# Rebalancing the feed-forward phase: weight rounding split between two engines, reordered TensorE schedule, and a two-part output step

A Trainium2 kernel in raw Bass, reviewed for correctness before it was run.

## The reference

~~~python
import numpy as np
import jax
import jax.numpy as jnp
def _softmax(x, axis=-1):
    return jax.nn.softmax(x, axis=axis)
def _gelu(x):
    return jax.nn.gelu(x, approximate=True)
def _silu(x):
    return jax.nn.silu(x)
def _sigmoid(x):
    return jax.nn.sigmoid(x)
def _layernorm(x, axis=-1, eps=1e-05):
    m = jnp.mean(x, axis=axis, keepdims=True)
    v = jnp.var(x, axis=axis, keepdims=True)
    return (x - m) / jnp.sqrt(v + eps)
def _scatter_add(tgt, idx, src, axis=0):
    return tgt.at[idx].add(src)
def _segment_sum(src, seg, n):
    return jax.ops.segment_sum(src, seg, n)
kernel_name = 'mk_xattn_ffn_d1_seqx_r4_c0eb26'
def setup_inputs(seed: int=0):
    np.random.seed(seed)
    _w = jnp.asarray
    def _rec_inputs():
        import jax
        import jax.numpy as jnp
        _rk = jax.random.key(seed)
        x = -0.0003929 + 0.9999 * jax.random.normal(jax.random.fold_in(_rk, 1), (8, 112, 512), jnp.float32)
        _lenS = 112 - jax.random.randint(jax.random.fold_in(_rk, 7), (8,), 0, max(1, 112 // 4) + 1, jnp.int32)
        _lenS2 = 375 - jax.random.randint(jax.random.fold_in(_rk, 8), (8,), 0, max(1, 375 // 4) + 1, jnp.int32)
        _ctx_1024P = jax.random.normal(jax.random.fold_in(_rk, 11), (8, 16, 256), jnp.float32)
        _ctx_1024c = jax.random.dirichlet(jax.random.fold_in(_rk, 511), 0.3 * jnp.ones((16,), jnp.float32), (8, 375))
        _ctx_1024t = jnp.einsum('bsk,bkd->bsd', _ctx_1024c, _ctx_1024P)
        _ctx_1024t = _ctx_1024t * jax.lax.rsqrt(jnp.mean(jnp.square(_ctx_1024t)) + 1e-12) * 0.953939
        ctx_1024 = 0.000227908 + 0.99994 * (_ctx_1024t + 0.3 * jax.random.normal(jax.random.fold_in(_rk, 611), (8, 375, 256), jnp.float32))
        return (x, ctx_1024)
    x, ctx_1024 = _rec_inputs()
    def _L0_xattn_setup():
        import jax, jax.numpy as jnp
        import numpy as np
        EPS = 1e-05
        def rmsnorm(x, g, eps=EPS):
            var = jnp.mean(jnp.square(x), axis=-1, keepdims=True)
            return x * jax.lax.rsqrt(var + eps) * g
        key = jax.random.key(seed)
        ks = jax.random.split(key, 8)
        B, Sq, Skv = (2, 1024, 128)
        dim, cdim, H, D = (512, 256, 16, 128)
        inner = H * D
        s = lambda f: 1.0 / np.sqrt(f)
        return {'hidden_states': jax.random.normal(ks[0], (B, Sq, dim), jnp.float32), 'encoder_hidden_states': jax.random.normal(ks[1], (B, Skv, cdim), jnp.float32), 'Wq': jax.random.normal(ks[2], (dim, inner), jnp.float32) * s(dim), 'Wk': jax.random.normal(ks[3], (cdim, inner), jnp.float32) * s(cdim), 'Wv': jax.random.normal(ks[4], (cdim, inner), jnp.float32) * s(cdim), 'Wo': jax.random.normal(ks[5], (inner, dim), jnp.float32) * s(inner), 'gq': jnp.ones((D,), jnp.float32), 'gk': jnp.ones((D,), jnp.float32)}
    _L0_xattn_all = _L0_xattn_setup()
    _L0_xattn_in = {k: v for k, v in _L0_xattn_all.items() if k in ('Wq', 'Wk', 'Wv', 'Wo', 'gq', 'gk')}
    del _L0_xattn_all
    def _L0_ffn_setup():
        import jax, jax.numpy as jnp
        import numpy as np
        Q = 127.0
        def _round_ste(v):
            return v + jax.lax.stop_gradient(jnp.round(v) - v)
        def quantize_rowwise(x):
            absmax = jnp.max(jnp.abs(x), axis=1, keepdims=True)
            q = jnp.clip(_round_ste(x * (Q / absmax)), -Q, Q)
            return (q, absmax)
        def quantize_global(w):
            absmax = jnp.max(jnp.abs(w))
            q = jnp.clip(_round_ste(w * (Q / absmax)), -Q, Q)
            return (q, absmax)
        def int8_matmul_dequant_bias(a_q, b_q_t, state_a, state_b, bias):
            acc = jnp.matmul(a_q, b_q_t)
            return acc * (state_a * state_b / (Q * Q)) + bias
        key = jax.random.key(seed)
        k1, k2, k3, k4, k5 = jax.random.split(key, 5)
        B, S, D, H = (4, 512, 512, 2048)
        x = jax.random.normal(k1, (B, S, D), dtype=jnp.float32)
        W1 = jax.random.normal(k2, (H, D), dtype=jnp.float32) * (1.0 / np.sqrt(D))
        B1 = jax.random.normal(k3, (H,), dtype=jnp.float32) * 0.02
        W2 = jax.random.normal(k4, (D, H), dtype=jnp.float32) * (1.0 / np.sqrt(H))
        B2 = jax.random.normal(k5, (D,), dtype=jnp.float32) * 0.02
        return {'x': x, 'W1': W1, 'B1': B1, 'W2': W2, 'B2': B2}
    _L0_ffn_all = _L0_ffn_setup()
    _L0_ffn_in = {k: v for k, v in _L0_ffn_all.items() if k in ('W1', 'B1', 'W2', 'B2')}
    del _L0_ffn_all
    return {'x': x, 'ctx_1024': ctx_1024, 'L0_xattn_Wq': _L0_xattn_in['Wq'], 'L0_xattn_Wk': _L0_xattn_in['Wk'], 'L0_xattn_Wv': _L0_xattn_in['Wv'], 'L0_xattn_Wo': _L0_xattn_in['Wo'], 'L0_xattn_gq': _L0_xattn_in['gq'], 'L0_xattn_gk': _L0_xattn_in['gk'], 'L0_ffn_W1': _L0_ffn_in['W1'], 'L0_ffn_B1': _L0_ffn_in['B1'], 'L0_ffn_W2': _L0_ffn_in['W2'], 'L0_ffn_B2': _L0_ffn_in['B2']}
def reference(x, ctx_1024, L0_xattn_Wq, L0_xattn_Wk, L0_xattn_Wv, L0_xattn_Wo, L0_xattn_gq, L0_xattn_gk, L0_ffn_W1, L0_ffn_B1, L0_ffn_W2, L0_ffn_B2):
    import jax
    import jax.numpy as jnp
    def _L0_xattn_ref(hidden_states, encoder_hidden_states, Wq, Wk, Wv, Wo, gq, gk):
        import jax, jax.numpy as jnp
        import numpy as np
        EPS = 1e-05
        def rmsnorm(x, g, eps=EPS):
            var = jnp.mean(jnp.square(x), axis=-1, keepdims=True)
            return x * jax.lax.rsqrt(var + eps) * g
        B, Sq, _ = hidden_states.shape
        Skv = encoder_hidden_states.shape[1]
        D = gq.shape[0]
        H = Wq.shape[1] // D
        scale = 1.0 / np.sqrt(D)
        q = (hidden_states @ Wq).reshape(B, Sq, H, D)
        k = (encoder_hidden_states @ Wk).reshape(B, Skv, H, D)
        v = (encoder_hidden_states @ Wv).reshape(B, Skv, H, D)
        q = rmsnorm(q, gq)
        k = rmsnorm(k, gk)
        scores = jnp.einsum('bqhd,bkhd->bhqk', q, k) * scale
        attn = jax.nn.softmax(scores, axis=-1)
        out = jnp.einsum('bhqk,bkhd->bqhd', attn, v)
        out = out.reshape(B, Sq, H * D)
        return out @ Wo
    def _L0_ffn_ref(x, W1, B1, W2, B2):
        import jax, jax.numpy as jnp
        import numpy as np
        Q = 127.0
        def _round_ste(v):
            return v + jax.lax.stop_gradient(jnp.round(v) - v)
        def quantize_rowwise(x):
            absmax = jnp.max(jnp.abs(x), axis=1, keepdims=True)
            q = jnp.clip(_round_ste(x * (Q / absmax)), -Q, Q)
            return (q, absmax)
        def quantize_global(w):
            absmax = jnp.max(jnp.abs(w))
            q = jnp.clip(_round_ste(w * (Q / absmax)), -Q, Q)
            return (q, absmax)
        def int8_matmul_dequant_bias(a_q, b_q_t, state_a, state_b, bias):
            acc = jnp.matmul(a_q, b_q_t)
            return acc * (state_a * state_b / (Q * Q)) + bias
        X1 = x.reshape(-1, x.shape[-1])
        X1_q, sX1 = quantize_rowwise(X1)
        W1_q, sW1 = quantize_global(W1)
        X2_pre = int8_matmul_dequant_bias(X1_q, W1_q.T, sX1, sW1, B1)
        X2 = jax.nn.gelu(X2_pre, approximate=True)
        X2_q, sX2 = quantize_rowwise(X2)
        W2_q, sW2 = quantize_global(W2)
        out = int8_matmul_dequant_bias(X2_q, W2_q.T, sX2, sW2, B2)
        return out.reshape(*x.shape[:-1], -1)
    x = x + _L0_xattn_ref(_layernorm(x, axis=-1), ctx_1024, L0_xattn_Wq, L0_xattn_Wk, L0_xattn_Wv, L0_xattn_Wo, L0_xattn_gq, L0_xattn_gk)
    x = x + _L0_ffn_ref(_layernorm(x, axis=-1), L0_ffn_W1, L0_ffn_B1, L0_ffn_W2, L0_ffn_B2)
    return x
_drawn_inputs = setup_inputs
def setup_inputs(seed=0):
    import zlib
    import numpy as np
    out = dict(_drawn_inputs(seed))
    spreads = {'L0_xattn_gq': (1.0, 0.2), 'L0_xattn_gk': (1.0, 0.2)}
    factors = {'L0_ffn_B2': 3.974}
    for name, (base, spread) in spreads.items():
        noise = np.random.default_rng([zlib.crc32(name.encode()), seed]).standard_normal(out[name].shape)
        drawn = base * np.exp(spread * noise) if base else spread * noise
        out[name] = jnp.asarray(drawn.astype(out[name].dtype))
    for name, factor in factors.items():
        out[name] = (out[name] * factor).astype(out[name].dtype)
    return out
~~~

## The kernel before

This version passed the check below.

Parts that the change does not touch are left out, as marked.

~~~python
from contextlib import ExitStack
import concourse.bass as bass
from concourse import mybir
from concourse.alu_op_type import AluOpType as ALU
ACT = mybir.ActivationFunctionType
AX = mybir.AxisListType
F32 = mybir.dt.float32
F32R = mybir.dt.float32r
BF16 = mybir.dt.bfloat16
P = 128
B, SQ, SKV = 8, 112, 375
D, CD, H, DH, F = 512, 256, 16, 128, 2048
TOK = B * SQ
NT = TOK // P
G = 2
NG = H // G
NB = 4
NI = NG * B // NB
HT = NB * SQ
KT, CT = D // P, CD // P
KC = 3
KP = SKV // KC
WCH = 2 * D * F // (P * 1024)
SK = SKV + 1
GROUPS = (range(0, 4), range(4, NT))
EPS = 1e-5
QMAX = 127.0
MAGIC = 1.5 * 2.0 ** 23
LN_EXP_TABLES = 6
PRODUCTS = ((0, 0), (0, 1), (1, 0))
def wait(eng, sem, value):
    if isinstance(value, int) and value <= 0:
        return
    eng.wait_ge(sem, value)
def settle(eng, sem):
    eng.sem_inc(sem, 1)
def steps(it):
    return [(it, b) for b in range(1, NB)] + [(it + 1, 0)]
def run(eng, step):
    step(0, 0)
    for it, b in steps(0):
# ... lines 42 to 45 left out
    for it, b in steps(NI - 1) + [(NI, 1), (NI, 2)]:
        step(it, b)
def by_halves(eng, step):
    step(0, 0, 0)
    for half in range(2):
# ... lines 51 to 63 left out
class Chain:
    def __init__(self, eng, sem):
        self.eng, self.sem, self.n = eng, sem, 0
    def __call__(self, ins):
        self.n += 1
        ins.then_inc(self.sem, 1)
        self.eng.wait_ge(self.sem, self.n)
def attention(nc, ctx, x, ctx_t, ctx_r, wq, wk, wv, wo, gq, gk, w12, shared):
    Y = shared.Y
    def sb(name, shape, dt=F32):
        return ctx.enter_context(nc.sbuf_tensor(name, shape, dt))
    def halves(name, shape):
        return [sb(name + part, shape, F32R) for part in ("_hi", "_lo")]
    def sem(name):
        return ctx.enter_context(nc.semaphore(name))
# ... lines 79 to 87 left out
    CTX = halves("CTX", [P, NB, KC, CD])
    WQ = halves("WQ", [P, KT, G * DH])
    WK = halves("WK", [P, CT, G * DH])
    WV = halves("WV", [P, CT, G * DH])
    WO = halves("WO", [P, G, D])
# ... lines 93 to 96 left out
    Q = halves("Q", [P, G, HT])
    qf = sb("qf", [P, G, HT])
    qr = sb("qr", [P, G, HT])
    O = halves("O", [P, G, HT])
    K = [halves(f"K{s}", [P, G, SK]) for s in range(2)]
    ksq = sb("ksq", [P, G, SK])
    KSQ = halves("KSQ", [P, G, SK])
# ... lines 104 to 106 left out
    PT = [halves(f"PT{s}", [P, KC, G * SQ]) for s in range(2)]
    PC = halves("PC", [P, CT, G, HT])
    kps = [ctx.enter_context(nc.psum_tensor(f"kps{h}", [P, 512], F32)) for h in range(G)]
    sps = [ctx.enter_context(nc.psum_tensor(f"sps{h}", [P, 512], F32)) for h in range(G)]
    xps = [ctx.enter_context(nc.psum_tensor(f"xps{h}", [P, 512], F32)) for h in range(2)]
    tps = ctx.enter_context(nc.psum_tensor("tps", [P, 512], F32))
    cps = ctx.enter_context(nc.psum_tensor("cps", [P, 512], F32))
# ... lines 114 to 135 left out
    ctx_r_v = ctx_r.rearrange("b (c p) d -> b p c d", p=KP)
    block = ctx.enter_context(nc.Block())
    @block.sync
    def _(sp):
        for j in range(NT):
            sp.dma_start(Y[:, j * D:(j + 1) * D], x_rows[:, j, :]).then_inc(d_x[j], 16)
        sp.dma_start(g[:, 0:1], gq.rearrange("(p a) -> p a", a=1)).then_inc(d_g, 16)
        sp.dma_start(g[:, 1:2], gk.rearrange("(p a) -> p a", a=1)).then_inc(d_g, 16)
# ... lines 144 to 153 left out
        def weights(it, b):
# ... lines 155 to 161 left out
            if b == 2:
# ... lines 163 to 165 left out
                if first_of(it, NI - 1):
                    wait(sp, p_q, G * NI)
                    for c in range(WCH // 2):
                        sp.dma_start(shared.W1[:, c * 1024:(c + 1) * 1024], w12[c]).then_inc(shared.d_w1, 16)
                else:
                    sp.dma_start(wst[:, :], w12[it + 1]).then_inc(d_wm, 16)
            if b == 3:
                wait(sp, s_wb, 4 * it + 2)
                sp.dma_start(b2, wk_v[:, :, after, :]).then_inc(d_b, 16)
                if first_of(it, NI - 1):
                    wait(sp, p_k, G * NB * NI)
                    sp.dma_start(shared.X[:, :, :], x_rows).then_inc(shared.d_x, 16)
        def step(it, b, half):
            if half is not None:
                context(half * NB + b)
            if first_of(it, 0) and b == 1:
# ... lines 182 to 187 left out
    def _(pool):
# ... lines 189 to 194 left out
        def split(raw, hi, lo, sem_, done):
            settle(pool, n_pool)
            pool.tensor_scalar(hi, raw, 1.0, 0.0, ALU.mult, ALU.add).then_inc(sem_, 1)
            wait(pool, sem_, done + 1)
            pool.tensor_tensor(lo, raw, hi.bitcast(F32), ALU.subtract).then_inc(sem_, 1)
        def flat(t):
            return t[:, :, :].rearrange("p a b -> p (a b)")
# ... lines 202 to 234 left out
        def split_wk(it):
            wait(pool, d_b, 16 * (2 * it + 2))
            wait(pool, p_k, G * NB * it + G * NB)
            split(raw_b[:, :], flat(WK[0]), flat(WK[1]), s_wb, 4 * it + 2)
        def step(it, b, half=None):
            if lives(it, b, 0):
                if half is not None and (half, b) != (0, 0):
                    split_ctx_t(half, b)
                if b == 0:
                    q_squares(it)
                k_squares(it, b)
                if half is not None:
                    split_ctx(half, b)
            if b == 0 and not first_of(it, 0):
# ... lines 249 to 257 left out
            if b == 3:
                split_wk(it)
                if first_of(it, NI - 1):
                    for n in range(2):
                        pool.wait_ge(v_wred, n + 1)
                        pool.partition_all_reduce(shared.wall[:, n:n + 1], wred[:, n:n + 1], P,
                                                  bass.bass_isa.ReduceOp.max).then_inc(shared.s_wall, 1)
        pool.wait_ge(d_b, 16)
        split(raw_b[:, :], flat(WK[0]), flat(WK[1]), s_wb, 0)
# ... lines 267 to 271 left out
    def _(pe):
# ... lines 273 to 281 left out
        def q_projection(it):
            if first_of(it, 0):
                pe.wait_ge(s_xl, NT)
                pe.wait_ge(s_wa, 2)
            else:
                pe.wait_ge(s_wa, 4 * it)
                pe.wait_ge(a_lnq, G * it)
# ... lines 289 to 298 left out
        def k_projection(it, b):
            t = it * NB + b
            if b == 0:
                pe.wait_ge(s_wb, 2 if isinstance(it, int) and it == 0 else 4 * it)
            pe.wait_ge(s_ct, 2 * NB * (it // NG) + 2 * b + 2)
            for h in range(G):
# ... lines 305 to 357 left out
        def v_projection(i):
            pe.wait_ge(s_wb, 4 * i + 6)
            pe.wait_ge(v_pclo, NB * i + NB)
            pe.wait_ge(a_lnq, G * min(i + 2, NI) if isinstance(i, int) else G * i + 2 * G)
            pe.wait_ge(v_y, 4 * i + 1)
            for h in range(G):
# ... lines 364 to 370 left out
        def o_projection(i):
            pe.wait_ge(s_wa, 4 * i + 6)
            pe.wait_ge(v_olo, G * i + G)
            pe.wait_ge(a_lnq, G * min(i + 3, NI) if isinstance(i, int) else G * i + 3 * G)
            for oc in range(D // P):
                if oc >= 2:
                    pe.wait_ge(v_y, 4 * i + oc)
                n = 0
                for h in range(G):
                    for st, mo in PRODUCTS:
                        ins = pe.matmul(xps[oc % 2][:, 0:HT], WO[st][:, h, oc * P:(oc + 1) * P], O[mo][:, h, :],
                                        start=(n == 0), stop=(n == 3 * G - 1))
                        n += 1
                ins.then_inc(p_y, 1)
        def step(it, b):
            t = it * NB + b
            new, two, three = lives(it, b, 0), lives(it, b, 2), lives(it, b, 3)
            if lives(it, b, 1):
                for h in range(G):
                    scores(it if b else it - 1, t - 1, (b - 1) % NB, h)
                    k_norm(t - 1, h)
            if two:
# ... lines 393 to 401 left out
            if three:
                prob_ctx(it if b == 3 else it - 1, t - 3, (b - 3) % NB, 0)
            if b == 0 and new:
                q_norms(it)
            if three:
                prob_ctx(it if b == 3 else it - 1, t - 3, (b - 3) % NB, 1)
            if b == 0 and not (first_of(it, 0) or first_of(it, 1)):
                o_projection(it - 2)
# ... lines 410 to 414 left out
    def _(act):
        act.add_instruction(mybir.InstLoadActFuncSet(
            name=nc.get_next_instruction_name(), engine=mybir.EngineType.Activation,
            act_func_set_id=LN_EXP_TABLES, ins=[], outs=[]))
        act.wait_ge(s_eps, 1)
        act.wait_ge(s_mv, 1)
        act.activation(rstd[:, 0, :], mv[:, :, 1], ACT.Ln, bias=eps[:, :]).then_inc(s_act, 1)
        act.wait_ge(s_act, 1)
        act.activation(rstd[:, 1, :], rstd[:, 0, :], ACT.Exp, scale=-0.5).then_inc(s_act, 1)
        act.wait_ge(s_g, 1)
        for j in range(NT):
            act.wait_ge(s_xt, j + 1)
            act.activation(XT[0][:, :, j * P:(j + 1) * P], xps[j % 2][:, :].rearrange("p (k n) -> p k n", k=KT),
                           ACT.Copy).then_inc(s_xh, 1)
        def q_evacuate(it):
            for h in range(G):
                act.wait_ge(p_q, G * it + h + 1)
                wait(act, v_qlo, G * it + (h + 1 - G))
                act.activation(qr[:, h, :], xps[h][:, 0:HT], ACT.Square)
                act.activation(qf[:, h, :], xps[h][:, 0:HT], ACT.Copy, scale=g[:, 2:3]).then_inc(a_qf, 1)
        def q_norm(it):
            for h in range(G):
                act.wait_ge(p_qn, G * it + h + 1)
                act.activation(qr[:, h, :], xps[h][:, 0:HT], ACT.Ln, bias=eps[:, :], scale=1.0 / DH)\
                   .then_inc(a_lnq, 1)
            for h in range(G):
                act.wait_ge(a_lnq, G * it + h + 1)
                act.activation(qr[:, h, :], qr[:, h, :], ACT.Exp, scale=-0.5).then_inc(a_rq, 1)
        def q_high(it):
            for h in range(G):
                act.wait_ge(v_qn, G * it + h + 1)
                act.activation(Q[0][:, h, :], qf[:, h, :], ACT.Copy).then_inc(a_qhi, 1)
        def k_evacuate(it, b):
            t, s = it * NB + b, b % 2
            for h in range(G):
# ... lines 450 to 452 left out
                if isinstance(it, int) and t < 2:
                    pass
                else:
                    act.wait_ge(p_s, G * t + (h + 1 - 2 * G))
                act.activation(K[s][0][:, h, :], kps[h][:, 0:SK], ACT.Copy).then_inc(a_khi, 1)
        def k_norm_ln(t, h):
            act.wait_ge(p_n, G * t + h + 1)
            wait(act, v_max, G * t + (h + 1 - G))
            act.activation(kr[0:SQ, h, :], kps[h][0:SQ, 0:SK], ACT.Ln, bias=eps[0:SQ, :], scale=1.0 / DH)\
               .then_inc(a_ln, 1)
        def k_norm_exp(t, h):
            act.wait_ge(a_ln, G * t + h + 1)
            act.activation(kr[0:SQ, h, :], kr[0:SQ, h, :], ACT.Exp, scale=-0.5).then_inc(a_rk, 1)
        def exponentials(t, b):
            s = b % 2
            act.wait_ge(v_nb, t + 1)
            for h in range(G):
                act.activation(prob[s][0:SQ, h, 0:SKV], prob[s][0:SQ, h, 0:SKV], ACT.Exp,
                               bias=small[s][0:SQ, 1, h:h + 1], accum_out=small[s][0:SQ, 2, h:h + 1])\
                   .then_inc(a_exp, 1)
        def prob_high(t, b, h):
# ... lines 474 to 477 left out
            act.activation(PT[s][0][0:KP, :, h * SQ:(h + 1) * SQ],
                           tps[0:KP, 0:KC * SQ].rearrange("p (c n) -> p c n", c=KC), ACT.Copy).then_inc(a_pthi, 1)
        def prob_ctx_high(t, b):
            act.wait_ge(p_c, t + 1)
            act.activation(PC[0][:, :, :, b * SQ:(b + 1) * SQ],
                           cps[:, 0:CT * G * SQ].rearrange("p (c h n) -> p c h n", c=CT, h=G), ACT.Copy)\
               .then_inc(a_pchi, 1)
        def o_high(i):
            for h in range(G):
                act.wait_ge(p_o, G * i + h + 1)
                act.activation(O[0][:, h, :], xps[h][:, 0:HT], ACT.Copy).then_inc(a_ohi, 1)
        def step(it, b):
            t = it * NB + b
# ... lines 491 to 515 left out
            if first_of(it, NI) and b == 1:
                act.wait_ge(shared.s_wsc, 1)
                act.wait_ge(shared.d_w1, 16 * (WCH // 2))
                round_weights(act, shared, shared.W1[:, 0:2048], 0)
        run(act, step)
        o_high(NI - 1)
        for c in range(1, 4):
            round_weights(act, shared, shared.W1[:, c * 2048:(c + 1) * 2048], 0)
    @block.vector
    def _(dve):
        link = Chain(dve, s_dve)
        for j in range(NT):
            dve.wait_ge(d_x[j], 16)
            link(dve.bn_stats(stats[:, j, :], Y[:, j * D:(j + 1) * D]))
            ins = dve.bn_aggr(mv[:, j, :], stats[:, j, :])
        ins.then_inc(s_mv, 1)
        dve.wait_ge(d_g, 32)
        link(dve.tensor_tensor(g[:, 3:4], g[:, 0:1], g[:, 1:2], ALU.mult))
        dve.tensor_scalar(g[:, 2:3], g[:, 3:4], float(DH) ** -0.5, None, ALU.mult).then_inc(s_g, 1)
        dve.wait_ge(s_act, 2)
        newton(dve, link, rstd, mv[:, :, 1])
        for j in range(NT):
            dve.tensor_scalar(Y[:, j * D:(j + 1) * D], Y[:, j * D:(j + 1) * D], mv[:, j, 0:1], rstd[:, 1, j:j + 1],
                              ALU.subtract, ALU.mult).then_inc(s_xn, 1)
        for j in range(NT):
            dve.wait_ge(s_xh, j + 1)
            dve.tensor_tensor(XT[1][:, :, j * P:(j + 1) * P], xps[j % 2][:, :].rearrange("p (k n) -> p k n", k=KT),
                              XT[0][:, :, j * P:(j + 1) * P].bitcast(F32), ALU.subtract).then_inc(s_xl, 1)
        dve.wait_ge(s_xt, NT)
        dve.memset(Y[:, :], 0.0).then_inc(v_y, 1)
        def weight_factors():
            wsc = shared.wsc
            dve.wait_ge(shared.s_wall, 2)
            dve.tensor_scalar(wsc[:, 2:4], shared.wall[:, :], 1.0 / (QMAX * QMAX), None, ALU.mult)
            link(dve.reciprocal(wsc[:, 0:2], shared.wall[:, :]))
            dve.tensor_scalar(wsc[:, 0:2], wsc[:, 0:2], QMAX, None, ALU.mult).then_inc(shared.s_wsc, 1)
        def chunk_max(c):
            dve.wait_ge(d_wm, 16 * c + 16)
# ... lines 554 to 556 left out
        def q_normed(it, h):
            dve.wait_ge(a_rq, G * it + h + 1)
            dve.tensor_tensor(qf[:, h, :], qf[:, h, :], qr[:, h, :], ALU.mult).then_inc(v_qn, 1)
        def q_low(it, h):
            dve.wait_ge(a_qhi, G * it + h + 1)
            dve.tensor_tensor(Q[1][:, h, :], qf[:, h, :], Q[0][:, h, :].bitcast(F32), ALU.subtract).then_inc(v_qlo, 1)
        def k_low(t, b):
            s = b % 2
            for h in range(G):
                dve.wait_ge(a_khi, G * t + h + 1)
                dve.tensor_tensor(K[s][1][:, h, :], kps[h][:, 0:SK], K[s][0][:, h, :].bitcast(F32), ALU.subtract)\
                   .then_inc(v_klo, 1)
        def score_max(t, b):
            s = b % 2
            for h in range(G):
# ... lines 572 to 576 left out
                dve.tensor_tensor_reduce(prob[s][0:SQ, h, 0:SKV], sps[h][0:SQ, 0:SKV], kr[0:SQ, h, 0:SKV],
                                         1.0, -3.0e38, ALU.mult, ALU.max, small[s][0:SQ, 0, h:h + 1])\
                   .then_inc(v_max, 1)
            dve.wait_ge(v_max, G * t + G)
            dve.tensor_scalar(small[s][0:SQ, 1, :], small[s][0:SQ, 0, :], -1.0, None, ALU.mult).then_inc(v_nb, 1)
        def normalise(t, b):
            s = b % 2
# ... lines 584 to 586 left out
            for h in range(G):
                dve.tensor_scalar(prob[s][0:SQ, h, 0:SKV], prob[s][0:SQ, h, 0:SKV], small[s][0:SQ, 3, h:h + 1],
                                  None, ALU.mult).then_inc(v_pn, 1)
        def prob_low(t, b, h):
            s = b % 2
            dve.wait_ge(a_pthi, G * t + h + 1)
            dve.tensor_tensor(PT[s][1][0:KP, :, h * SQ:(h + 1) * SQ],
                              tps[0:KP, 0:KC * SQ].rearrange("p (c n) -> p c n", c=KC),
                              PT[s][0][0:KP, :, h * SQ:(h + 1) * SQ].bitcast(F32), ALU.subtract).then_inc(v_ptlo, 1)
        def prob_ctx_low(t, b):
            dve.wait_ge(a_pchi, t + 1)
            dve.tensor_tensor(PC[1][:, :, :, b * SQ:(b + 1) * SQ],
                              cps[:, 0:CT * G * SQ].rearrange("p (c h n) -> p c h n", c=CT, h=G),
                              PC[0][:, :, :, b * SQ:(b + 1) * SQ].bitcast(F32), ALU.subtract).then_inc(v_pclo, 1)
        def o_low(i):
            for h in range(G):
                dve.wait_ge(a_ohi, G * i + h + 1)
                dve.tensor_tensor(O[1][:, h, :], xps[h][:, 0:HT], O[0][:, h, :].bitcast(F32), ALU.subtract)\
                   .then_inc(v_olo, 1)
        def y_add(i, oc):
            dve.wait_ge(p_y, 4 * i + oc + 1)
            dve.wait_ge(v_y, 4 * i + oc + 1)
            out = Y[:, bass.ds(oc * TOK + (i // NG) * HT, HT)]
            dve.tensor_tensor(out, out, xps[oc % 2][:, 0:HT], ALU.add).then_inc(v_y, 1)
        def step(it, b):
            t = it * NB + b
# ... lines 613 to 626 left out
                prob_ctx_low(t - 3, (b - 3) % NB)
            if b == 1 and new:
                chunk_max(it)
            if first_of(it, NI - 1) and b == 2:
                dve.wait_ge(v_wm, WCH)
                for n in range(2):
                    dve.tensor_reduce(wred[:, n:n + 1], wmax[:, n * WCH // 2:(n + 1) * WCH // 2], AX.X, ALU.max)\
                       .then_inc(v_wred, 1)
            if first_of(it, NI) and b == 0:
                weight_factors()
            if b == 0:
                summed = not (first_of(it, 0) or first_of(it, 1))
                for oc in range(D // P):
                    if new and oc < G:
                        q_normed(it, oc)
                    if summed:
                        y_add(it - 2, oc)
                    if new and oc < G:
                        q_low(it, oc)
        run(dve, step)
        o_low(NI - 1)
        for oc in range(D // P):
            y_add(NI - 1, oc)
            finish_weights(dve, shared, shared.W1[:, oc * 2048:(oc + 1) * 2048], shared.W1q[oc][:, :], oc)
def newton(dve, link, r, var):
    link(dve.tensor_scalar(r[:, 3, :], var, EPS, -0.5, ALU.add, ALU.mult))
    link(dve.tensor_tensor(r[:, 2, :], r[:, 1, :], r[:, 1, :], ALU.mult))
    link(dve.tensor_tensor(r[:, 2, :], r[:, 2, :], r[:, 3, :], ALU.mult))
    link(dve.tensor_scalar(r[:, 2, :], r[:, 2, :], 1.5, None, ALU.add))
    link(dve.tensor_tensor(r[:, 1, :], r[:, 1, :], r[:, 2, :], ALU.mult))
def round_weights(act, shared, w, n):
    act.activation(w, w, ACT.Copy, bias=MAGIC, scale=shared.wsc[:, n:n + 1]).then_inc(shared.s_round, 1)
def finish_weights(dve, shared, w, wq_, n):
    dve.wait_ge(shared.s_round, n + 1)
    dve.tensor_scalar(wq_, w, MAGIC, None, ALU.subtract).then_inc(shared.s_wq, 1)
def ffn(nc, ctx, w12, b1, b2, out, shared):
    Y, X, wsc = shared.Y, shared.X, shared.wsc
    def sb(name, shape, dt=F32):
        return ctx.enter_context(nc.sbuf_tensor(name, shape, dt))
    def sem(name):
        return ctx.enter_context(nc.semaphore(name))
    FT = F // P
    NC = F // 512
    ident, eps = shared.ident, shared.eps
    identb = sb("f_identb", [P, P], BF16)
    W1q, W2 = shared.W1q, sb("W2", [P, FT * D])
    W2q = sb("W2q", [P, FT, D], BF16)
    B1 = sb("B1", [P, F])
    B2 = sb("B2", [P, D])
    stats = sb("f_stats", [P, NT, 6])
    mv = sb("f_mv", [P, NT, 2])
    rstd = sb("f_rstd", [P, 4, NT])
    amax = sb("amax", [P, 4, NT])
    hmax = sb("hmax", [P, 4, NT])
    xn = sb("xn", [P, NT, D])
    xq = sb("xq", [P, NT, D], BF16)
    xqT = sb("xqT", [P, KT, TOK], BF16)
    h = [sb(f"h{s}", [P, F]) for s in range(2)]
    hq = sb("hq", [P, F], BF16)
    hqT = [sb(f"hqT{s}", [P, FT, P], BF16) for s in range(2)]
    y2 = sb("y2", [P, D])
    acc = ctx.enter_context(nc.psum_tensor("acc", [P, NC, 512], F32))
    tp = [ctx.enter_context(nc.psum_tensor(f"tp{s}", [P, 512], F32)) for s in range(3)]
    yps = ctx.enter_context(nc.psum_tensor("yps", [P, 512], F32))
    d_w2, d_b, d_out = [sem(f"d_w2{c}") for c in range(4)], sem("d_bias"), sem("d_out")
    s_id, s_dve, s_stats, s_factor, s_xn2, s_xr = (
        sem(n) for n in ("f_id", "f_dve", "s_stats", "s_factor", "s_xn2", "s_xr"))
    s_yt, s_x1, s_mv, s_act, s_xq, s_xqt, s_xqc = (
        sem(n) for n in ("s_yt", "s_x1", "f_mv_", "f_act", "s_xq", "s_xqt", "s_xqc"))
    s_acc, s_h, s_gelu, s_hs, s_hr, s_hq, s_ht, s_htc, s_o, s_fin = (
        sem(n) for n in ("s_acc", "s_h", "s_gelu", "s_hs", "s_hr", "s_hq", "s_ht", "s_htc", "s_o", "s_fin"))
    out_rows = out.rearrange("(j p) d -> p j d", p=P)
    block = ctx.enter_context(nc.Block())
    @block.sync
    def _(sp):
        for c in range(4):
            for n in (2 * c, 2 * c + 1):
                sp.dma_start(W2[:, n * 1024:(n + 1) * 1024], w12[WCH // 2 + n]).then_inc(d_w2[c], 16)
        sp.dma_start(B1[:, :], b1.rearrange("(a f) -> a f", a=1).to_broadcast([P, F])).then_inc(d_b, 16)
        sp.dma_start(B2[:, :], b2.rearrange("(a f) -> a f", a=1).to_broadcast([P, D])).then_inc(d_b, 16)
        for j in range(NT):
            sp.wait_ge(s_fin, j + 1)
            sp.dma_start(out_rows[:, j, :], X[:, j, :]).then_inc(d_out, 16)
        sp.wait_ge(d_out, 16 * NT)
    @block.gpsimd
    def _(pool):
        pool.tensor_copy(identb[:, :], ident[:, :]).then_inc(s_id, 1)
    @block.tensor
    def _(pe):
        for j in range(NT):
            wait(pe, s_x1, j - 2)
            for oc in range(D // P):
                ins = pe.transpose(tp[j % 3][:, oc * P:(oc + 1) * P],
                                   Y[:, oc * TOK + j * P:oc * TOK + (j + 1) * P], ident[:, :])
            ins.then_inc(s_yt, 1)
        pe.wait_ge(s_x1, NT)
        pe.wait_ge(s_id, 1)
        def turn_x(j):
            pe.wait_ge(s_xq, j + 1)
# ... lines 726 to 730 left out
        def up(j):
            pe.wait_ge(s_xqc, j + 1)
            for c in range(NC):
                wait(pe, s_h, NC * (j - 1) + c + 1)
                for k in range(KT):
                    ins = pe.matmul(acc[:, c, :], xqT[:, k, j * P:(j + 1) * P], W1q[k][:, c * 512:(c + 1) * 512],
                                    start=(k == 0), stop=(k == KT - 1))
                ins.then_inc(s_acc, 1)
        def turn(j):
            if j == 0:
                pe.wait_ge(s_xqc, NT)
            pe.wait_ge(s_hq, j + 1)
            for q in range(4):
                n = 4 * j + q
                wait(pe, s_htc, n - 2)
                tb = tp[n % 3][:, :].bitcast(BF16)
                for k in range(4):
                    f = 4 * q + k
                    ins = pe.transpose(tb[:, k * P:(k + 1) * P], hq[:, f * P:(f + 1) * P], identb[:, :])
                ins.then_inc(s_ht, 1)
        def down(j):
            pe.wait_ge(s_htc, 4 * j + 4)
            wait(pe, s_fin, j)
            if j == 0:
                pe.wait_ge(shared.s_wq, 8)
            for f in range(FT):
                ins = pe.matmul(yps[:, :], hqT[j % 2][:, f, :], W2q[:, f, :], start=(f == 0), stop=(f == FT - 1))
            ins.then_inc(s_o, 1)
        for j in GROUPS[0]:
            turn_x(j)
        up(0)
        for j in GROUPS[1]:
            turn_x(j)
        for j in range(NT + 1):
            if j + 1 < NT:
                up(j + 1)
            if j < NT:
                turn(j)
            if j > 0:
                down(j - 1)
    @block.scalar
    def _(act):
        for n, js in enumerate(GROUPS):
            js = slice(js[0], js[-1] + 1)
            act.wait_ge(s_mv, n + 1)
            act.activation(rstd[:, 0, js], mv[:, js, 1], ACT.Ln, bias=eps[:, :]).then_inc(s_act, 1)
            act.wait_ge(s_act, 2 * n + 1)
            act.activation(rstd[:, 1, js], rstd[:, 0, js], ACT.Exp, scale=-0.5).then_inc(s_act, 1)
        for n, js in enumerate(GROUPS):
            act.wait_ge(s_factor, n + 1)
            for j in js:
                act.activation(xn[:, j, :], xn[:, j, :], ACT.Copy, bias=MAGIC, scale=amax[:, 1, j:j + 1])\
                   .then_inc(s_xr, 1)
            for j in js:
                act.wait_ge(s_xqt, j + 1)
                act.activation(xqT[:, :, j * P:(j + 1) * P],
                               tp[j % 3][:, :].bitcast(BF16)[:, 0:512].rearrange("p (a b) -> p a b", a=KT),
                               ACT.Copy).then_inc(s_xqc, 1)
        def round_w2(c):
            act.wait_ge(d_w2[c], 32)
            round_weights(act, shared, W2[:, c * 2048:(c + 1) * 2048], 1)
        def gelu(j):
            act.wait_ge(s_h, NC * (j + 1))
            act.activation(h[j % 2][:, :], h[j % 2][:, :], ACT.Gelu_apprx_tanh).then_inc(s_gelu, 1)
        def hidden_magic(j):
            act.wait_ge(s_hs, j + 1)
            act.activation(h[j % 2][:, :], h[j % 2][:, :], ACT.Copy, bias=MAGIC, scale=hmax[:, 1, j:j + 1])\
               .then_inc(s_hr, 1)
        def hidden_columns(j):
            for q in range(4):
                act.wait_ge(s_ht, 4 * j + q + 1)
                if q == 0:
                    wait(act, s_o, j - 1)
                act.activation(hqT[j % 2][:, 4 * q:4 * q + 4, :],
                               tp[(4 * j + q) % 3][:, :].bitcast(BF16)[:, 0:512].rearrange("p (a b) -> p a b", a=4),
                               ACT.Copy).then_inc(s_htc, 1)
        round_w2(0)
        round_w2(1)
        gelu(0)
        hidden_magic(0)
        round_w2(2)
        round_w2(3)
        for j in range(NT):
            if j + 1 < NT:
                gelu(j + 1)
            hidden_columns(j)
            if j + 1 < NT:
                hidden_magic(j + 1)
    @block.vector
    def _(dve):
        link = Chain(dve, s_dve)
        def add_attention(j):
            dve.wait_ge(s_yt, j + 1)
            dve.tensor_tensor(X[:, j, :], X[:, j, :], tp[j % 3][:, :], ALU.add).then_inc(s_x1, 1)
        def row_stats(j):
            dve.wait_ge(s_x1, j + 1)
            dve.bn_stats(stats[:, j, :], X[:, j, :]).then_inc(s_stats, 1)
        def row_norms(js):
            r = slice(js[0], js[-1] + 1)
            newton(dve, link, rstd[:, :, r], mv[:, r, 1])
            for j in js:
                dve.tensor_scalar(xn[:, j, :], X[:, j, :], mv[:, j, 0:1], rstd[:, 1, j:j + 1],
                                  ALU.subtract, ALU.mult).then_inc(s_xn2, 1)
            for j in js:
                dve.wait_ge(s_xn2, j + 1)
                ins = dve.tensor_reduce(amax[:, 0, j:j + 1], xn[:, j, :], AX.X, ALU.max, apply_absolute_value=True)
            link(ins)
            dve.tensor_scalar(amax[:, 2, r], amax[:, 0, r], wsc[:, 2:3], None, ALU.mult)
            link(dve.reciprocal(amax[:, 1, r], amax[:, 0, r]))
            dve.tensor_scalar(amax[:, 1, r], amax[:, 1, r], QMAX, None, ALU.mult).then_inc(s_factor, 1)
        def quantise(js):
            for j in js:
                dve.wait_ge(s_xr, j + 1)
                dve.tensor_scalar(xq[:, j, :], xn[:, j, :], MAGIC, None, ALU.subtract).then_inc(s_xq, 1)
        dve.wait_ge(shared.d_x, 16)
        for js in GROUPS:
            for j in js:
                add_attention(j)
                if j > js[0]:
                    row_stats(j - 1)
            row_stats(js[-1])
            for j in js:
                dve.wait_ge(s_stats, j + 1)
                ins = dve.bn_aggr(mv[:, j, :], stats[:, j, :])
            ins.then_inc(s_mv, 1)
        dve.wait_ge(s_act, 2)
        row_norms(GROUPS[0])
        dve.wait_ge(s_act, 4)
        row_norms(GROUPS[1])
        quantise(GROUPS[0])
        quantise(GROUPS[1])
        dve.wait_ge(d_b, 32)
        def finish_w2(c):
            q = W2q[:, :, :].rearrange("p a b -> p (a b)")[:, c * 2048:(c + 1) * 2048]
            finish_weights(dve, shared, W2[:, c * 2048:(c + 1) * 2048], q, 4 + c)
        def dequantise(j):
            for c in range(NC):
                dve.wait_ge(s_acc, NC * j + c + 1)
                if j >= 2 and c == 0:
                    dve.wait_ge(s_hq, j - 1)
                dve.scalar_tensor_tensor(out=h[j % 2][:, c * 512:(c + 1) * 512], in0=acc[:, c, :],
                                         scalar=amax[:, 2, j:j + 1], in1=B1[:, c * 512:(c + 1) * 512],
                                         op0=ALU.mult, op1=ALU.add).then_inc(s_h, 1)
        def hidden_scale(j):
            dve.wait_ge(s_gelu, j + 1)
            link(dve.tensor_reduce(hmax[:, 0, j:j + 1], h[j % 2][:, :], AX.X, ALU.max, apply_absolute_value=True))
            link(dve.tensor_scalar(hmax[:, 2, j:j + 1], hmax[:, 0, j:j + 1], wsc[:, 3:4], None, ALU.mult))
            link(dve.reciprocal(hmax[:, 3, j:j + 1], hmax[:, 0, j:j + 1]))
            dve.tensor_scalar(hmax[:, 1, j:j + 1], hmax[:, 3, j:j + 1], QMAX, None, ALU.mult).then_inc(s_hs, 1)
        def hidden_round(j):
            dve.wait_ge(s_hr, j + 1)
            wait(dve, s_ht, 4 * j)
            dve.tensor_scalar(hq[:, :], h[j % 2][:, :], MAGIC, None, ALU.subtract).then_inc(s_hq, 1)
        def finish(j):
            dve.wait_ge(s_o, j + 1)
            link(dve.scalar_tensor_tensor(out=y2[:, :], in0=yps[:, :], scalar=hmax[:, 2, j:j + 1], in1=B2[:, :],
                                          op0=ALU.mult, op1=ALU.add))
            link(dve.tensor_tensor(X[:, j, :], X[:, j, :], y2[:, :], ALU.add))
            dve.sem_inc(s_fin, 1)
        dequantise(0)
        finish_w2(0)
        finish_w2(1)
        hidden_scale(0)
        for j in range(NT):
            if j + 1 < NT:
                dequantise(j + 1)
            hidden_round(j)
            if j == 0:
                finish_w2(2)
                finish_w2(3)
            if j > 1:
                finish(j - 2)
            if j + 1 < NT:
                hidden_scale(j + 1)
        finish(NT - 2)
        finish(NT - 1)
class Shared:
    def __init__(self, nc, ctx):
        def sb(name, shape, dt=F32):
            return ctx.enter_context(nc.sbuf_tensor(name, shape, dt))
        self.Y = sb("Y", [P, KT * TOK])
        xt, ct = KT * TOK, NB * CT * SK
        early, late = self.region(nc, ctx, "early", 2 * xt + 1024), self.region(nc, ctx, "late", 2 * ct)
        self.XT = [early(f"XT{n}", xt * n, [P, KT, TOK], F32R) for n in range(2)]
        self.wst = early("wst", 2 * xt, [P, 1024], F32)
        self.W1 = early("W1", 0, [P, KT * F], F32)
        self.CTXT = [late(f"CTXT{n}", ct * n, [P, NB, CT, SK], F32R) for n in range(2)]
        self.X = late("X", 0, [P, NT, D], F32)
        self.W1q = [late("W1q0", NT * D, [P, F], BF16), late("W1q1", NT * D + F // 2, [P, F], BF16),
                    early("W1q2", 0, [P, F], BF16), early("W1q3", F // 2, [P, F], BF16)]
        self.ident, self.eps = sb("ident", [P, P]), sb("eps", [P, 1])
        self.wall = sb("wall", [P, 2])
        self.wsc = sb("wsc", [P, 4])
        self.d_w1, self.d_x, self.s_wall, self.s_wsc, self.s_round, self.s_wq = (
            ctx.enter_context(nc.semaphore(n)) for n in ("d_w1", "d_x_again", "s_wall", "s_wsc", "s_round", "s_wq"))
    @staticmethod
    def region(nc, ctx, name, words):
        base = (nc.sbuf_base + 31) // 32 * 32
        ctx.enter_context(nc.sbuf_tensor(name, [P, words], F32))
        def place(part, word, shape, dt):
            return nc.alloc_sbuf_tensor_at(part, shape, dt, offset=base + 4 * word)
        return place
def build(nc, x, ctx_t, ctx_r, wq, wk, wv, wo, gq, gk, w12, b1, b2, out):
    with ExitStack() as both:
        shared = Shared(nc, both)
        with ExitStack() as ctx:
            attention(nc, ctx, x, ctx_t, ctx_r, wq, wk, wv, wo, gq, gk, w12, shared)
        with ExitStack() as ctx:
            ffn(nc, ctx, w12, b1, b2, out, shared)
def kernel(**inputs):
    import numpy as np
    import concourse.bacc as bacc
    from concourse.bass_utils import run_bass_kernel_spmd
    x = np.ascontiguousarray(inputs["x"]).reshape(TOK, D)
    c = np.ascontiguousarray(inputs["ctx_1024"])
    ctx_t = np.zeros((B, CD, SK), c.dtype)
# ... lines 947 to 957 left out
    args = [nc.dram_tensor(k, v.shape, mybir.dt.from_np(v.dtype), kind="ExternalInput").ap()
            for k, v in arrays.items()]
    args.append(nc.dram_tensor("out_0", (TOK, D), F32, kind="ExternalOutput").ap())
# ... lines 961 to 964 left out
~~~

## The change

The change shortens the critical path of the feed-forward phase. Three of the four W1 chunks get their final subtraction on ScalarE at the start of that phase, W2 rounding moves into idle slots, and separate semaphores `s_wq1` and `s_wq2` gate the two weight matrices. TensorE runs `down(j - 1)` before `turn(j)`. The output step is split into `scale_output`, which frees the `yps` bank early through `s_y2`, and `finish`, which adds into X later.

~~~diff
--- before.py
+++ after.py
@@ -644,22 +644,27 @@
                     if new and oc < G:
                         q_low(it, oc)
         run(dve, step)
         o_low(NI - 1)
+        finish_w1(dve, shared, 0)
         for oc in range(D // P):
             y_add(NI - 1, oc)
-            finish_weights(dve, shared, shared.W1[:, oc * 2048:(oc + 1) * 2048], shared.W1q[oc][:, :], oc)
 def newton(dve, link, r, var):
     link(dve.tensor_scalar(r[:, 3, :], var, EPS, -0.5, ALU.add, ALU.mult))
     link(dve.tensor_tensor(r[:, 2, :], r[:, 1, :], r[:, 1, :], ALU.mult))
     link(dve.tensor_tensor(r[:, 2, :], r[:, 2, :], r[:, 3, :], ALU.mult))
     link(dve.tensor_scalar(r[:, 2, :], r[:, 2, :], 1.5, None, ALU.add))
     link(dve.tensor_tensor(r[:, 1, :], r[:, 1, :], r[:, 2, :], ALU.mult))
 def round_weights(act, shared, w, n):
     act.activation(w, w, ACT.Copy, bias=MAGIC, scale=shared.wsc[:, n:n + 1]).then_inc(shared.s_round, 1)
-def finish_weights(dve, shared, w, wq_, n):
-    dve.wait_ge(shared.s_round, n + 1)
-    dve.tensor_scalar(wq_, w, MAGIC, None, ALU.subtract).then_inc(shared.s_wq, 1)
+def finish_w1(eng, shared, c):
+    eng.wait_ge(shared.s_round, c + 1)
+    w = shared.W1[:, c * 2048:(c + 1) * 2048]
+    if eng.engine == mybir.EngineType.Activation:
+        ins = eng.activation(shared.W1q[c][:, :], w, ACT.Copy, bias=-MAGIC)
+    else:
+        ins = eng.tensor_scalar(shared.W1q[c][:, :], w, MAGIC, None, ALU.subtract)
+    ins.then_inc(shared.s_wq1, 1)
 def ffn(nc, ctx, w12, b1, b2, out, shared):
     Y, X, wsc = shared.Y, shared.X, shared.wsc
     def sb(name, shape, dt=F32):
         return ctx.enter_context(nc.sbuf_tensor(name, shape, dt))
@@ -688,10 +693,10 @@
     acc = ctx.enter_context(nc.psum_tensor("acc", [P, NC, 512], F32))
     tp = [ctx.enter_context(nc.psum_tensor(f"tp{s}", [P, 512], F32)) for s in range(3)]
     yps = ctx.enter_context(nc.psum_tensor("yps", [P, 512], F32))
     d_w2, d_b, d_out = [sem(f"d_w2{c}") for c in range(4)], sem("d_bias"), sem("d_out")
-    s_id, s_dve, s_stats, s_factor, s_xn2, s_xr = (
-        sem(n) for n in ("f_id", "f_dve", "s_stats", "s_factor", "s_xn2", "s_xr"))
+    s_id, s_dve, s_stats, s_factor, s_xn2, s_xr, s_wq2, s_y2 = (
+        sem(n) for n in ("f_id", "f_dve", "s_stats", "s_factor", "s_xn2", "s_xr", "s_wq2", "s_y2"))
     s_yt, s_x1, s_mv, s_act, s_xq, s_xqt, s_xqc = (
         sem(n) for n in ("s_yt", "s_x1", "f_mv_", "f_act", "s_xq", "s_xqt", "s_xqc"))
     s_acc, s_h, s_gelu, s_hs, s_hr, s_hq, s_ht, s_htc, s_o, s_fin = (
         sem(n) for n in ("s_acc", "s_h", "s_gelu", "s_hs", "s_hr", "s_hq", "s_ht", "s_htc", "s_o", "s_fin"))
@@ -749,47 +754,54 @@
                     ins = pe.transpose(tb[:, k * P:(k + 1) * P], hq[:, f * P:(f + 1) * P], identb[:, :])
                 ins.then_inc(s_ht, 1)
         def down(j):
             pe.wait_ge(s_htc, 4 * j + 4)
-            wait(pe, s_fin, j)
+            wait(pe, s_y2, j)
             if j == 0:
-                pe.wait_ge(shared.s_wq, 8)
+                pe.wait_ge(s_wq2, 4)
             for f in range(FT):
                 ins = pe.matmul(yps[:, :], hqT[j % 2][:, f, :], W2q[:, f, :], start=(f == 0), stop=(f == FT - 1))
             ins.then_inc(s_o, 1)
         for j in GROUPS[0]:
             turn_x(j)
+        pe.wait_ge(shared.s_wq1, 4)
         up(0)
         for j in GROUPS[1]:
             turn_x(j)
         for j in range(NT + 1):
             if j + 1 < NT:
                 up(j + 1)
+            if j > 0:
+                down(j - 1)
             if j < NT:
                 turn(j)
-            if j > 0:
-                down(j - 1)
     @block.scalar
     def _(act):
+        for c in range(1, 4):
+            finish_w1(act, shared, c)
         for n, js in enumerate(GROUPS):
             js = slice(js[0], js[-1] + 1)
             act.wait_ge(s_mv, n + 1)
             act.activation(rstd[:, 0, js], mv[:, js, 1], ACT.Ln, bias=eps[:, :]).then_inc(s_act, 1)
             act.wait_ge(s_act, 2 * n + 1)
             act.activation(rstd[:, 1, js], rstd[:, 0, js], ACT.Exp, scale=-0.5).then_inc(s_act, 1)
+        def round_w2(c):
+            act.wait_ge(d_w2[c], 32)
+            round_weights(act, shared, W2[:, c * 2048:(c + 1) * 2048], 1)
+        round_w2(0)
+        round_w2(1)
         for n, js in enumerate(GROUPS):
             act.wait_ge(s_factor, n + 1)
             for j in js:
                 act.activation(xn[:, j, :], xn[:, j, :], ACT.Copy, bias=MAGIC, scale=amax[:, 1, j:j + 1])\
                    .then_inc(s_xr, 1)
+            if n == 0:
+                round_w2(2)
             for j in js:
                 act.wait_ge(s_xqt, j + 1)
                 act.activation(xqT[:, :, j * P:(j + 1) * P],
                                tp[j % 3][:, :].bitcast(BF16)[:, 0:512].rearrange("p (a b) -> p a b", a=KT),
                                ACT.Copy).then_inc(s_xqc, 1)
-        def round_w2(c):
-            act.wait_ge(d_w2[c], 32)
-            round_weights(act, shared, W2[:, c * 2048:(c + 1) * 2048], 1)
         def gelu(j):
             act.wait_ge(s_h, NC * (j + 1))
             act.activation(h[j % 2][:, :], h[j % 2][:, :], ACT.Gelu_apprx_tanh).then_inc(s_gelu, 1)
         def hidden_magic(j):
@@ -803,14 +815,11 @@
                     wait(act, s_o, j - 1)
                 act.activation(hqT[j % 2][:, 4 * q:4 * q + 4, :],
                                tp[(4 * j + q) % 3][:, :].bitcast(BF16)[:, 0:512].rearrange("p (a b) -> p a b", a=4),
                                ACT.Copy).then_inc(s_htc, 1)
-        round_w2(0)
-        round_w2(1)
         gelu(0)
+        round_w2(3)
         hidden_magic(0)
-        round_w2(2)
-        round_w2(3)
         for j in range(NT):
             if j + 1 < NT:
                 gelu(j + 1)
             hidden_columns(j)
@@ -830,8 +839,10 @@
             newton(dve, link, rstd[:, :, r], mv[:, r, 1])
             for j in js:
                 dve.tensor_scalar(xn[:, j, :], X[:, j, :], mv[:, j, 0:1], rstd[:, 1, j:j + 1],
                                   ALU.subtract, ALU.mult).then_inc(s_xn2, 1)
+        def row_factors(js):
+            r = slice(js[0], js[-1] + 1)
             for j in js:
                 dve.wait_ge(s_xn2, j + 1)
                 ins = dve.tensor_reduce(amax[:, 0, j:j + 1], xn[:, j, :], AX.X, ALU.max, apply_absolute_value=True)
             link(ins)
@@ -852,18 +863,23 @@
             for j in js:
                 dve.wait_ge(s_stats, j + 1)
                 ins = dve.bn_aggr(mv[:, j, :], stats[:, j, :])
             ins.then_inc(s_mv, 1)
+        def finish_w2(c):
+            dve.wait_ge(shared.s_round, 4 + c + 1)
+            dve.tensor_scalar(W2q[:, 4 * c:4 * c + 4, :].rearrange("p a b -> p (a b)"),
+                              W2[:, c * 2048:(c + 1) * 2048], MAGIC, None, ALU.subtract).then_inc(s_wq2, 1)
         dve.wait_ge(s_act, 2)
         row_norms(GROUPS[0])
+        row_factors(GROUPS[0])
         dve.wait_ge(s_act, 4)
         row_norms(GROUPS[1])
         quantise(GROUPS[0])
+        row_factors(GROUPS[1])
+        finish_w2(0)
+        finish_w2(1)
         quantise(GROUPS[1])
         dve.wait_ge(d_b, 32)
-        def finish_w2(c):
-            q = W2q[:, :, :].rearrange("p a b -> p (a b)")[:, c * 2048:(c + 1) * 2048]
-            finish_weights(dve, shared, W2[:, c * 2048:(c + 1) * 2048], q, 4 + c)
         def dequantise(j):
             for c in range(NC):
                 dve.wait_ge(s_acc, NC * j + c + 1)
                 if j >= 2 and c == 0:
@@ -880,31 +896,35 @@
         def hidden_round(j):
             dve.wait_ge(s_hr, j + 1)
             wait(dve, s_ht, 4 * j)
             dve.tensor_scalar(hq[:, :], h[j % 2][:, :], MAGIC, None, ALU.subtract).then_inc(s_hq, 1)
+        def scale_output(j):
+            dve.wait_ge(s_o, j + 1)
+            dve.scalar_tensor_tensor(out=y2[:, :], in0=yps[:, :], scalar=hmax[:, 2, j:j + 1], in1=B2[:, :],
+                                     op0=ALU.mult, op1=ALU.add).then_inc(s_y2, 1)
         def finish(j):
-            dve.wait_ge(s_o, j + 1)
-            link(dve.scalar_tensor_tensor(out=y2[:, :], in0=yps[:, :], scalar=hmax[:, 2, j:j + 1], in1=B2[:, :],
-                                          op0=ALU.mult, op1=ALU.add))
-            link(dve.tensor_tensor(X[:, j, :], X[:, j, :], y2[:, :], ALU.add))
-            dve.sem_inc(s_fin, 1)
+            dve.wait_ge(s_y2, j + 1)
+            dve.tensor_tensor(X[:, j, :], X[:, j, :], y2[:, :], ALU.add).then_inc(s_fin, 1)
         dequantise(0)
-        finish_w2(0)
-        finish_w2(1)
+        finish_w2(2)
         hidden_scale(0)
         for j in range(NT):
+            if j > 1:
+                scale_output(j - 2)
             if j + 1 < NT:
                 dequantise(j + 1)
             hidden_round(j)
             if j == 0:
-                finish_w2(2)
                 finish_w2(3)
             if j > 1:
                 finish(j - 2)
             if j + 1 < NT:
                 hidden_scale(j + 1)
-        finish(NT - 2)
-        finish(NT - 1)
+        for j in (NT - 2, NT - 1):
+            if j == NT - 1:
+                dve.wait_ge(s_fin, j)
+            scale_output(j)
+            finish(j)
 class Shared:
     def __init__(self, nc, ctx):
         def sb(name, shape, dt=F32):
             return ctx.enter_context(nc.sbuf_tensor(name, shape, dt))
@@ -920,10 +940,10 @@
                     early("W1q2", 0, [P, F], BF16), early("W1q3", F // 2, [P, F], BF16)]
         self.ident, self.eps = sb("ident", [P, P]), sb("eps", [P, 1])
         self.wall = sb("wall", [P, 2])
         self.wsc = sb("wsc", [P, 4])
-        self.d_w1, self.d_x, self.s_wall, self.s_wsc, self.s_round, self.s_wq = (
-            ctx.enter_context(nc.semaphore(n)) for n in ("d_w1", "d_x_again", "s_wall", "s_wsc", "s_round", "s_wq"))
+        self.d_w1, self.d_x, self.s_wall, self.s_wsc, self.s_round, self.s_wq1 = (
+            ctx.enter_context(nc.semaphore(n)) for n in ("d_w1", "d_x_again", "s_wall", "s_wsc", "s_round", "s_wq1"))
     @staticmethod
     def region(nc, ctx, name, words):
         base = (nc.sbuf_base + 31) // 32 * 32
         ctx.enter_context(nc.sbuf_tensor(name, [P, words], F32))
~~~

## The check

The check is the build for the chip, then a run in the instruction-level simulator with its race detector on. The run must end, and the outputs must be finite and agree with the reference within bounds. The ways it can end:

A. it passes
B. a data race: two accesses to the same memory (SBUF, PSUM or DRAM) that nothing orders, a PSUM bank conflict among them
C. a semaphore race: a wait that different increments can meet, or an increment or clear that is not ordered with a wait and can change what the wait sees
D. deadlock or hang: instructions wait on each other for ever, whether the build finds the cycle, the simulator stops, or the run times out
E. NaN or inf turns up in an output or on the way
F. wrong values: finite, but they differ from the reference by more than the check allows
G. a read of memory that was never written or still holds another tile's data, or an access out of bounds
H. the build refuses the kernel: no space, an operand or instruction that the hardware rules do not allow, or a check of the builder such as low-precision accumulation
I. the chip stops the program with an error

## The review, before the run

**W1 aliasing.** `W1q2` and `W1q3` occupy words 0..2047 of the early region, which is W1 chunk 0.
- DVE reads chunk 0 in `finish_w1(dve, shared, 0)` inside the attention block. ACT overwrites it only in the next block.
- The block boundary already has to order engines, because ffn's `tp` reuses the `xps` banks without any wait.
- `W1q0` (late words 3584..4607) lies over CTXT1. Its write follows `o_low(NI - 1)`, which follows `a_ohi`, `p_o` and all the K projections in PE order. X ends at word 3583. Safe.

**Semaphore counts.**
- `s_round`: ACT gives 1..4 for W1, then 5..8 for W2 chunks 0, 1, 2, 3 in that order. The waits are `c + 1` and `4 + c + 1`. Right.
- `s_wq1`: one increment from DVE and three from ACT; PE waits for the total, 4, before `up(0)`.
- `s_wq2`: four from DVE; `down(0)` waits for 4, and `finish_w2(3)` comes after `hidden_round(0)`, which needs only `hidden_magic(0)`.
- `s_y2` reaches 7. `down(j)` waits for j, so `yps` is rewritten only after `scale_output(j - 1)` has read it.

**Deadlock.**
- In PE trip j, `down(j-1)` needs `s_htc` 4j (from `turn(j-1)`, the trip before) and `s_y2` j-1.
- That value comes from `scale_output(j-2)` at the head of DVE trip j, which needs only `down(j-2)`.
- `turn(j)` needs `hidden_round(j)`, which needs `up(j+1)`, already issued in the same PE trip.
- In the tail, `scale_output(5)` needs `s_o` 6, so `down(5)`, so `s_y2` 5, which trip 6 gives. No cycle.
- The front half also closes: `quantise(GROUPS[0])` needs `s_xr` 4 after `s_factor` 1, and `s_factor` 2 follows it.

**Other buffers.** `hqT` is held by `s_o`, `hq` by `s_ht`, `acc` by `s_h` and `tp` by `s_htc`; all still hold after the reorder. `row_factors` waits on `s_xn2` for each row. The slice `W2q[:, 4 * c:4 * c + 4, :]` is the same 2048 elements as before.

**Numerics and legality.** `ACT.Copy` with `bias=-MAGIC` undoes the magic number exactly, and integers up to 127 are exact in bf16. The kernel already uses an immediate bias with Copy. `eng.engine` is a new attribute use and a small build risk.

**`y2`, the place that deserves the least trust.** It is one buffer: `scale_output(j)` writes it and `finish(j)` reads it. The read after write is held by `dve.wait_ge(s_y2, j + 1)`. What remains is the next `scale_output` overwriting `y2` while the previous `finish` may still be reading it.
- The old `finish` put `link` on the X addition, so every read of `y2` had completed before the next write. The new one only increments `s_fin`.
- In trips 2 to 5, `hidden_scale(j + 1)` follows `finish(j - 2)`. Its links wait for later DVE instructions, so the read has completed.
- In trip 6, `if j + 1 < NT` is false. `finish(4)` is then followed directly by the tail's `scale_output(5)`.
- The tail waits on `s_fin` only under `if j == NT - 1`, so the pair 5→6 is covered and the pair 4→5 is not.
- The wait for `s_o` 6 does not help. `down(5)` depends on `s_y2` 5, which is `scale_output(4)`, and not on `finish(4)`.

Only DVE program order separates that read from that write. On the chip a FIFO engine probably reads first. The detector may still require a semaphore: the kernel guards comparable reuse on one engine, as with `dve.wait_ge(s_hq, j - 1)` for `h`, and the tail guards its last pair. The Trainium skill's VectorE page measures only same-engine read after write as unsafe, so it does not decide this case. That is the main uncertainty.

Chances: A 0.39, B 0.52, C 0.01, D 0.02, E 0.01, F 0.01, G 0.01, H 0.03, I 0.00.

Forecast: B

## The result

The version failed with a data race.

~~~text
RaceCondition: Single-core race (core 0)
WRITE(y2) without proper synchronization with prior op READ(y2) which is DVE instruction #1185, but this WRITE is only synchronized with DVE instructions through #1183.
Prior Instruction I-4454 : DVE TensorTensor wait:S[s_y2]>=5 out=[dt.float32@X_55_set+2048:[[3584, 128], [1, 512]]] in=[dt.float32@X_55_set+2048:[[3584, 128], [1, 512]], dt.float32@y2_set:[[512, 128], [1, 512]]] op=AluOpType.add  update:S[s_fin]++1
Current Instruction I-4456 : DVE TensorScalarPtr wait:S[s_o]>=6 out=[dt.float32@y2_set:[[512, 128], [1, 512]]] in=[dt.float32@yps_set:[[512, 128], [1, 512]], dt.float32@hmax_set+19:[[28, 128], [1, 1]], dt.float32@B2_set:[[512, 128], [1, 512]]] op0=AluOpType.mult reverse0=False op1=AluOpType.add reverse1=False apply_transpose=False is_tensor_scalar_addr=False is_scalar_tensor_tensor=True is_tensor_tensor_scan=False negate_second_output=False  update:S[s_y2]++1
~~~

## The repair

A later version passed the same check. Against the failing version:

~~~diff
--- before.py
+++ after.py
@@ -893,18 +893,19 @@
             link(dve.tensor_scalar(hmax[:, 2, j:j + 1], hmax[:, 0, j:j + 1], wsc[:, 3:4], None, ALU.mult))
             link(dve.reciprocal(hmax[:, 3, j:j + 1], hmax[:, 0, j:j + 1]))
             dve.tensor_scalar(hmax[:, 1, j:j + 1], hmax[:, 3, j:j + 1], QMAX, None, ALU.mult).then_inc(s_hs, 1)
         def hidden_round(j):
             dve.wait_ge(s_hr, j + 1)
             wait(dve, s_ht, 4 * j)
             dve.tensor_scalar(hq[:, :], h[j % 2][:, :], MAGIC, None, ALU.subtract).then_inc(s_hq, 1)
         def scale_output(j):
             dve.wait_ge(s_o, j + 1)
+            wait(dve, s_fin, j)
             dve.scalar_tensor_tensor(out=y2[:, :], in0=yps[:, :], scalar=hmax[:, 2, j:j + 1], in1=B2[:, :],
                                      op0=ALU.mult, op1=ALU.add).then_inc(s_y2, 1)
         def finish(j):
             dve.wait_ge(s_y2, j + 1)
             dve.tensor_tensor(X[:, j, :], X[:, j, :], y2[:, :], ALU.add).then_inc(s_fin, 1)
         dequantise(0)
         finish_w2(2)
         hidden_scale(0)
         for j in range(NT):
@@ -914,20 +915,18 @@
                 dequantise(j + 1)
             hidden_round(j)
             if j == 0:
                 finish_w2(3)
             if j > 1:
                 finish(j - 2)
             if j + 1 < NT:
                 hidden_scale(j + 1)
         for j in (NT - 2, NT - 1):
-            if j == NT - 1:
-                dve.wait_ge(s_fin, j)
             scale_output(j)
             finish(j)
 class Shared:
     def __init__(self, nc, ctx):
         def sb(name, shape, dt=F32):
             return ctx.enter_context(nc.sbuf_tensor(name, shape, dt))
         self.Y = sb("Y", [P, KT * TOK])
         xt, ct = KT * TOK, NB * CT * SK
         early, late = self.region(nc, ctx, "early", 2 * xt + 1024), self.region(nc, ctx, "late", 2 * ct)
~~~

## Which parts matter

Each of these was run through the same check:

- only the part of the repair at lines 902 to 902 (from `dve.scalar_tensor_tensor(out=y2[:, :], in0=yps[:, :], scalar=hmax[:, 2`) of the failing version: passed the check
- only the part of the repair at lines 923 to 924 (from `if j == NT - 1:`) of the failing version: failed with a data race, as before

## Why

**The fault.** `y2` is one buffer that every output row tile uses in turn. The change split the old output step in two. `scale_output(j)` writes `y2`, and `finish(j)` reads it:

`dve.tensor_tensor(X[:, j, :], X[:, j, :], y2[:, :], ALU.add).then_inc(s_fin, 1)`

The read after the write is ordered by `dve.wait_ge(s_y2, j + 1)`. The opposite hazard, the next `scale_output` overwriting `y2` after that read, has no wait of its own. In the version before, `link` around the X addition made DVE wait for that addition before it went on. The new `finish` only raises `s_fin`.

**Which pair is bare.** NT is 7.
- In loop trips 2 to 5, `finish(j - 2)` is followed by `hidden_scale(j + 1)`. Its `link` calls wait for later DVE instructions before the next trip's `scale_output`. That covers the pairs 0→1 to 3→4.
- In trip 6, `if j + 1 < NT` is false. DVE issues `scale_output(4)`, `hidden_round(6)` and `finish(4)`, then goes straight to `scale_output(5)` in the tail.
- The tail waits on `s_fin` only under `if j == NT - 1:`. That covers 5→6 and leaves 4→5 open.

**The message agrees.**
- The prior instruction waits for `S[s_y2]>=5`, so j is 4. Its X offset of 2048 is 4 × 512.
- The current instruction waits for `S[s_o]>=6`, so j is 5. Its scalar at `hmax_set+19` is 2 × 7 + 5, which is `hmax[:, 2, 5]`.

The write is reported as synchronized through DVE instruction #1183, while the read is #1185. If the numbering counts only the three compute instructions of trip 6 listed above, #1183 is `scale_output(4)`.

That also fits the semaphores. `down(5)` raises `s_o` to 6 after waiting for `s_y2` to reach 5, and `scale_output(4)` gives that value. Nothing on this path waits for `finish(4)`. The message does not print the numbering rule, so this last match is a reading.

**The repair.** The added line in `scale_output` is `wait(dve, s_fin, j)`. `s_fin` reaches j only when `finish(0)` to `finish(j - 1)` have completed, so `y2` is free before each write, in the loop and in the tail alike. For j = 0 the helper `wait` emits nothing. The wait cannot hang: `finish(j - 1)` always stands earlier in DVE's program, and what it needs stands before it.

The line was run alone and passed. It is a real ordering edge from the completed read to the write, so it cures the hazard rather than hiding it.

Removing `if j == NT - 1:` and its `dve.wait_ge(s_fin, j)` is cleanup, because the new wait subsumes them. Run alone, that removal failed with a data race, as before.

Other changed areas (among them `finish_w1`, the `s_wq1` and `s_wq2` split, the W2 placement and `down` before `turn`) are untouched by the repair and have no part in this race. A narrower repair, dropping only the `if` so that both tail trips wait on `s_fin`, should also close 4→5; not run.

## On a chip

Nothing shown settles whether the chip would go wrong here. The Trainium skill's VectorE page measures stale data for a read after a write on the same engine with no semaphore, but it reports no case of a write after a read. From the code, `scale_output(5)` also waits for `down(5)`, but nothing orders `down(5)` after `finish(4)`: `down(5)` can end while DVE is still held at `hidden_round(6)`, so that wait need not give `finish(4)` any time. Harm is not excluded.

## The review in hindsight

The review forecast B and named the exact pair. The deciding step was to follow `y2` over the loop boundary: "In trip 6, `if j + 1 < NT` is false. `finish(4)` is then followed directly by the tail's `scale_output(5)`." It then saw that the tail guard covers 5→6 only.

It also closed the tempting way out. The `s_o` wait reaches back to `scale_output(4)` through `s_y2`, and not to `finish(4)`. The detector's message fits this, on the reading of #1183 given above.

It left 0.39 on a pass because it was unsure whether the detector demands a semaphore between two instructions of one engine. The two guards it named, `dve.wait_ge(s_hq, j - 1)` for the reuse of `h` and the guarded last pair of `y2`, both order a DVE write after a DVE read. They were a hint that it does, not proof.

## What to carry to other kernels

When a step that waited for its own completion is split or loses that wait, list every later write to the buffers it read and find what orders each one. An ordering supplied by an unrelated neighbour, here the `link` calls in `hidden_scale`, disappears in the trip where a condition skips that neighbour, so check the last trip and the tail separately. Put the wait for buffer reuse in the function that overwrites the buffer. Here the race detector demanded something that orders the overwrite after the completed read, even though the reader and the writer sit on the same engine.
